# A change to a kernel

A Trainium2 kernel in raw Bass. Each change is traced through the code before it is run; then its result is given, and at the end why.

## The inputs

The reference program's inputs, by name, type and shape:

~~~text
x: float32 [2, 512, 128]
ctx_768: float32 [2, 154, 96]
g_xattn: float32 [1]
g_ffn: float32 [1]
L0_xattn_Wq: float32 [128, 128]
L0_xattn_bq: float32 [128]
L0_xattn_Wk: float32 [96, 128]
L0_xattn_bk: float32 [128]
L0_xattn_Wv: float32 [96, 128]
L0_xattn_bv: float32 [128]
L0_xattn_Wo: float32 [128, 128]
L0_xattn_bo: float32 [128]
L0_ffn_gate_w: float32 [128, 8]
L0_ffn_w1: float32 [8, 128, 512]
L0_ffn_b1: float32 [8, 512]
L0_ffn_w2: float32 [8, 512, 128]
L0_ffn_b2: float32 [8, 128]
~~~

## The kernel

This version passes the check below. Parts that the changes do not touch are left out, as marked.

~~~python
from contextlib import ExitStack
import concourse.bass as bass
from concourse import mybir
F32 = mybir.dt.float32
BF16 = mybir.dt.bfloat16
I32 = mybir.dt.int32
ALU = mybir.AluOpType
ACT = mybir.ActivationFunctionType
AX = mybir.AxisListType
P = 128
NB, NQ, C = 2, 512, 128
NK, CK = 154, 96
H, D = 16, 8
T = NB * NQ // P
TB = NQ // P
KL = NK - P
G, J = 4, 4
PR = H // 2
RB = 3
E, FF = 8, 512
FC = FF // P
NBLK = T + E - 1
ROW = 2 * C + 4
NPT = 6
STK = 96
NC = 6
KPART = (0, 1, 2, 0, 1, 0)
KW = NB * C + NB * C // 2
U, UT = 4, 2
UQ = UT * P
WARM = (13, 14)
AHEAD = 8
CH = (J + 1) * G
SCALE = float(D) ** -0.5
CLAMP = 1e4
LIMIT = 0.95 * CLAMP / SCALE
GD, GA, GP = 14, 4, 4
EPS = 1e-5
def plan():
    steps = [("warm", 0, PLAN["warm0"]), ("ctxT", 0, 0), ("xT", 0, 0), ("k", 0, 0), ("q", 0, 0), ("warm", 1, PLAN["warm1"]),
             ("kT", 0, 0), ("qT", 0, 0), ("kLT", 0, 0)]
    first = [("max", 0, k) for k in range(5 * UT)]
    first.insert(PLAN["xT1"], ("xT", 1, 0))
    first.append(("shift", 0, 0))
    first.insert(PLAN["q1"], ("q", 1, 0))
    first.insert(PLAN["warmat"], ("warm", 3, PLAN["warm3"]))
    steps += first
    at = {}
    def put(when, *step):
        at.setdefault(when, []).append(step)
    put(PLAN["qT1"], "qT", 1, 0)
    put(PLAN["v"], "v", 0, 0)
    for u in range(U):
        t0 = CH * u
        if u + 1 < U:
            put(t0 + CH + PLAN["spread"], "spread", u + 1, 0)
            for k in range(5 * UT):
                put(t0 + PLAN["max0"] + k * PLAN["maxn"] // 8, "max", u + 1, k)
            put(t0 + PLAN["shift"], "shift", u + 1, 0)
        if u + 2 < U:
            put(t0 + PLAN["q"], "q", u + 2, 0)
            put(t0 + PLAN["qT"], "qT", u + 2, 0)
        if u == 0:
            put(t0 + PLAN["kT"], "kT", 1, 0)
            put(t0 + PLAN["spread"], "spread", 0, 0)
        for g in range(G):
            full = 4 * ((5 * g + 4) // 4) + 3
            when = t0 + full + PLAN["pv"]
            put(when, "pv", u, g)
            put(when + PLAN["turn"], "turn", u, g)
        when += PLAN["turn"]
        for kind in ("back", "out", "norm", "normedT", "route"):
            if kind == "normedT" and u == U - 1:
                put(when, "check", u, 0)
            when += PLAN[kind]
            put(when, kind, u, 0)
            if kind == "out" and u == U - 1:
                put(when, "warm", 2, PLAN["warm2"])
    for n in range(max(at) + 1):
        if n < U * CH:
            steps.append(("score", n // CH, n % CH))
        steps += at.get(n, [])
    return steps
PLAN = {
    "max0": 1, "maxn": 12, "shift": 16, "spread": 3, "q": 3, "qT": 7, "kT": 4, "qT1": 1, "v": 0,
    "pv": 4, "turn": 4, "back": 5, "out": 4, "norm": 8, "normedT": 4, "route": 7,
    "xT1": 5, "norm1": 1, "q1": 12, "warmat": 11, "warm0": 11, "warm1": 10, "warm2": 2, "warm3": 3}
WIDE = ("ctxT", "xT", "kT", "qT", "shift")
RING = ("k", "q", "kLT", "v", "max", "turn", "back", "check", "out", "normedT", "route")
class Wide:
    def __init__(self, place, before):
        self.place, self.before, self.turn = place, before, None
def fillings(steps):
    last, count, open_, of = [0, 0], 0, None, {}
    held = [0, 0]
    def new():
        place = min((n for n in range(2) if open_ is None or n != open_[0].place), key=lambda n: held[n])
        return Wide(place, last[place])
    for s in steps:
        if s[0] in WIDE:
            w = new()
            count += 1
            w.turn = count
            last[w.place] = held[w.place] = count
            of[s] = [w]
        elif s[0] == "score":
            if open_ is None:
                open_ = [new(), 0]
                held[open_[0].place] = 10 ** 6
            of[s] = [(open_[0], open_[1])]
            open_[1] += 1
            if open_[1] == 4:
                count += 1
                open_[0].turn = count
                last[open_[0].place] = held[open_[0].place] = count
                open_ = None
    assert open_ is None
    return of
def program(nc, a, out):
    ctx = ExitStack()
    with ctx:
        def sb(name, shape, dt=F32):
            return ctx.enter_context(nc.sbuf_tensor(name, shape, dt))
        def sem(name):
            return ctx.enter_context(nc.semaphore(name))
# ... lines 126 to 136 left out
        iota_i = sb("iota_i", [P, P], I32); io = sb("iota", [P, P]); iob = sb("iota_b", [P, P], BF16)
        ip_i = sb("iota_p_i", [P, 1], I32); ip = sb("iota_p", [P, 1])
        rev = sb("rev", [P, E]); first = sb("first", [P, E]); one8 = sb("ones8", [P, E])
        hi128 = sb("multiples_of_128", [P, NBLK + 1])
        tri = sb("before", [P, P], BF16); ones = sb("ones", [P, P], BF16)
# ... lines 142 to 162 left out
        row = sb("row", [P, T, ROW])
        xn2, x2 = row[:, :, 0:C], row[:, :, C:2 * C]
        rows = nc.dram_tensor("rows", (T * P, ROW), F32, kind="Internal").ap()
# ... lines 166 to 172 left out
        base = sb("first_block", [P, E]); end = sb("block_end", [P, E])
        sl = sb("slot_of_expert", [P, T, E]); slot = sb("slot", [P, T])
        ge = sb("block_ge", [P, T, NBLK + 1]); hs = sb("block_number", [P, T]); lo = sb("slot_in_block", [P, T])
        olo = sb("slot_one_hot", [P, T, P], BF16); rhs = sb("block_one_hot", [P, T, 3, NBLK], BF16)
        tokf = sb("slot_token", [P, NBLK]); gi = sb("gather_index", [P, NBLK], I32)
        sif = sb("scatter_f", [P, NBLK]); si = sb("scatter_index", [P, NBLK], I32)
        bge = sb("block_past", [P, NBLK, E]); bef = sb("block_expert_f", [P, NBLK])
        be = sb("block_expert", [P, NBLK], I32); ub = sb("blocks_used", [P, 1], I32)
        b1 = sb("b1_T", [P, E * FC]); xgT = sb("gathered_T", [P, 2, P])
        xg = qT[:].rearrange("p r q -> p (r q)").bitcast(F32)[:, 0:NBLK * ROW].rearrange("p (i c) -> p i c", i=NBLK)
# ... lines 183 to 186 left out
        flat = pt[:].rearrange("p n c q -> p n (c q)")
# ... lines 188 to 193 left out
        gn = sb("numbers", [P, NB * H]); gnc = sb("numbers_count", [P, 1]); others = sb("others", [P, 1], I32)
        ring = [ctx.enter_context(nc.psum_tensor(f"ring{i}", [P, 512], F32)) for i in range(RB)]
        pa = [ctx.enter_context(nc.psum_tensor(f"wide{i}", [P, 1024], F32)) for i in range(2)]
        pv = ctx.enter_context(nc.psum_tensor("pv", [P, 512], F32))
# ... lines 198 to 207 left out
        dv = sem("dve_chain"); pl = sem("pool_chain")
# ... lines 209 to 211 left out
        ring_full = sem("ring_full"); ring_free = sem("ring_free")
# ... lines 213 to 216 left out
        le_ready = sem("le_ready"); weight_ready = sem("weight_ready"); rows_out = sem("rows_out")
        oh_ready = sem("oh_ready"); rank_ps = sem("rank_ps"); olo_ready = sem("olo_ready"); inv_ps = sem("inv_ps")
        index_ready = sem("index_ready"); expert_ready = sem("expert_ready")
# ... lines 220 to 227 left out
        again = [(kind, u, 1) for u in range(U) for kind in ("back", "out", "norm", "normedT", "route")]
# ... lines 229 to 236 left out
        freed = [sum(x[0] != "out" for x in ringed[:n + 1]) for n in range(len(ringed))]
        odd_known = freed[at_ring[("check", U - 1, 0)]]
        last_free = freed[at_ring[steps[-1]]]
        def wide_of(u, g):
            return turn_of[((J + 1) * (G * u + g) + J) // 4]
        def blocks_used(eng):
            eng.wait_ge(expert_ready, 2)
            return eng.value_load(ub[0:1, 0:1], min_val=T, max_val=NBLK)
        def for_block(eng, used, i, work):
            if i < T:
                work(i)
            elif i < NBLK:
                with eng.If(used > i):
                    work(i)
        block = ctx.enter_context(nc.Block())
        def stack_k(copy, b, c):
            for par in range(2):
                src = kp[:, KPART[c], b * C:(b + 1) * C].rearrange("p (n m) -> p n m", m=2 * D)
                own = slice(D * par, D * par + D)
                o = ks[:, b * PR:(b + 1) * PR, par, 16 * c:16 * c + 16]
                copy(o[:, :, own], src[:, :, own]).then_inc(ks_ready[b], 1)
        @block.sync
        def _(sp):
            xv = a["x"].rearrange("b (t p) c -> p (b t) c", p=P)
            sp.dma_start(x[:, 0:TB, :], xv[:, 0:TB, :]).then_inc(x_in[0], 16)
            sp.dma_start(wk[:], a["L0_xattn_Wk"]).then_inc(wk_in, 16)
            sp.dma_start(wq[:], a["L0_xattn_Wq"]).then_inc(wq_in, 16)
            sp.dma_start(bias[:, 1, :], a["L0_xattn_bk"].partition_broadcast(P)).then_inc(bk_in, 16)
            sp.dma_start(bias[:, 0, :], a["L0_xattn_bq"].partition_broadcast(P)).then_inc(bq_in, 16)
            sp.dma_start(x[:, TB:T, :], xv[:, TB:T, :]).then_inc(x_in[1], 16)
            sp.dma_start(wv[:], a["L0_xattn_Wv"]).then_inc(wv_in, 16)
            sp.dma_start(bias[:, 2, :], a["L0_xattn_bv"].partition_broadcast(P)).then_inc(bv_in, 16)
            sp.dma_start(gates[:, 0:1], a["g_xattn"].partition_broadcast(P)).then_inc(gates_in, 16)
            sp.dma_start(gates[:, 1:2], a["g_ffn"].partition_broadcast(P)).then_inc(gates_in, 16)
            sp.dma_start(bias[:, 3, :], a["L0_xattn_bo"].partition_broadcast(P)).then_inc(bo_in, 16)
            sp.dma_start(wo[:], a["L0_xattn_Wo"]).then_inc(wo_in, 16)
            sp.dma_start(gw[:], a["L0_ffn_gate_w"]).then_inc(gw_in, 16)
            sp.dma_start(b1r[:], a["L0_ffn_b1"].rearrange("e (c p) -> (e c) p", p=P)).then_inc(b1_in, 16)
            sp.dma_start(b2[:], a["L0_ffn_b2"].partition_broadcast(P)).then_inc(b2_in, 16)
            w1v = a["L0_ffn_w1"].rearrange("e d f -> d e f")
            w2v = a["L0_ffn_w2"].rearrange("e (c p) n -> p e c n", p=P)
            for h in range(2):
                es = slice(h * E // 2, (h + 1) * E // 2)
                sp.dma_start(w1[:, es, :], w1v[:, es, :]).then_inc(w1_in, 16)
                for e in range(h * E // 2, (h + 1) * E // 2):
                    sp.dma_start(w2[:, e], w2v[:, e]).then_inc(w2_in, 16)
            rv = rows.rearrange("(t p) c -> p t c", p=P)
            def rows_of(n):
                for u in range(U):
                    sp.wait_ge(weight_ready, U * n + u + 1)
                    sp.dma_start(rv[:, UT * u:UT * u + UT, :], row[:, UT * u:UT * u + UT, :]).then_inc(rows_out, 16)
            rows_of(0)
            sp.wait_ge(ring_free, odd_known)
            with sp.If(sp.value_load(odd[0:1, 0:1], min_val=0, max_val=P * P) > 0):
                sp.wait_ge(rows_out, 16 * U)
                rows_of(1)
# ... lines 293 to 301 left out
            def exponentials(s):
                u = s[1]
                act.wait_ge(ring_free, freed[at_ring[s]])
                ts = slice(UT * u, UT * u + UT)
                nc.scalar.activation(le[:, ts, :], ld[:, ts, :], ACT.Exp).then_inc(le_ready, 1)
# ... lines 307 to 383 left out
            def copy_turned(i):
                act.wait_ge(xgT_ps, i + 1)
                if i >= 2:
                    act.wait_ge(h_ps, i - 1)
                nc.scalar.activation(xgT[:, i % 2], turned[i % 2][:, 0:P], ACT.Copy).then_inc(xgT_ready, 1)
            def gelu(i):
                act.wait_ge(hb_ready, i + 1)
                if i >= 2:
                    act.wait_ge(y_ps, i - 1)
                nc.scalar.activation(hT[:, i % 2], hb[:, i % 2], ACT.Gelu).then_inc(hidden_ready, 1)
# ... lines 394 to 400 left out
        def _(pool):
# ... lines 402 to 424 left out
            def inverse_std(b):
                ts = slice(b * TB, (b + 1) * TB)
                pool.wait_ge(aggr, TB * (b + 1))
                nc.gpsimd.tensor_scalar(ve[:, ts], mv[:, ts, 1], EPS, None, ALU.add).then_inc(pl, 1)
                pool.wait_ge(pl, b + 1)
                pool.wait_ge(cleared_half, 1)
                nc.gpsimd.tensor_tensor(rstd[:, ts], ve[:, ts], mhalf[:, ts], ALU.pow).then_inc(rstd_ready, 1)
# ... lines 432 to 445 left out
            nc.gpsimd.memset(vL[:].rearrange("p b g j m -> p (b g j m)"), 0.0).then_inc(cleared_v, 1)
            nc.gpsimd.memset(row[:, :, 2 * C:], 0.0).then_inc(cleared_row, 1)
            pool.wait_ge(gates_ready, 1)
            pool.wait_ge(bo_in, 16)
            nc.gpsimd.tensor_scalar(bias[:, 3, :], bias[:, 3, :], tg[:, 0:1], None, ALU.mult).then_inc(xb_ready, 1)
            pool.wait_ge(xb_ready, 1)
            for b in range(NB):
                pool.wait_ge(x_in[b], 16)
                nc.gpsimd.tensor_tensor(xb[:, b * TB:(b + 1) * TB, :], x[:, b * TB:(b + 1) * TB, :],
                                        bias[:, 3:4, :].to_broadcast([P, TB, C]), ALU.add).then_inc(xb_ready, 1)
            nc.gpsimd.iota(iota_i[:], [[1, P]], base=0, channel_multiplier=0).then_inc(iotas, 1)
            nc.gpsimd.iota(ip_i[:], [[0, 1]], base=0, channel_multiplier=1).then_inc(iotas, 1)
            nc.gpsimd.memset(ones[:], 1.0).then_inc(iotas, 1)
            nc.gpsimd.memset(one8[:], 1.0).then_inc(iotas, 1)
            pool.wait_ge(iotas, 4)
            nc.gpsimd.tensor_copy(io[:], iota_i[:]).then_inc(consts2, 1)
            nc.gpsimd.tensor_copy(iob[:], iota_i[:]).then_inc(consts2, 1)
            nc.gpsimd.memset(base[:, 0:1], 0.0).then_inc(consts2, 1)
            nc.gpsimd.tensor_copy(ip[:], ip_i[:]).then_inc(consts2, 1)
            nc.gpsimd.affine_select(out=tri[:], in_=ones[:], compare_op=ALU.is_gt, fill=0.0, base=0,
                                    pattern=[[1, P]], channel_multiplier=-1).then_inc(consts2, 1)
            pool.wait_ge(consts2, 5)
            nc.gpsimd.tensor_scalar(rev[:], io[:, 0:E], -1.0, float(E), ALU.mult, ALU.add).then_inc(consts2, 1)
            nc.gpsimd.tensor_scalar(first[:], io[:, 0:E], 0.0, 0.5, ALU.is_equal, ALU.mult).then_inc(consts2, 1)
            nc.gpsimd.tensor_scalar(hi128[:], io[:, 0:NBLK + 1], float(P), None, ALU.mult).then_inc(consts2, 1)
            def inverse_std2(u, n):
                ts = slice(UT * u, UT * u + UT)
                pool.wait_ge(aggr2, UT * (U * n + u + 1))
                nc.gpsimd.tensor_scalar(ve2[:, ts], mv2[:, ts, 1], EPS, None, ALU.add).then_inc(pl, 1)
                pool.wait_ge(pl, NB + U * n + u + 1)
                nc.gpsimd.tensor_tensor(rstd2[:, ts], ve2[:, ts], mhalf[:, ts], ALU.pow).then_inc(rstd2_ready, 1)
            for u in range(U):
                inverse_std2(u, 0)
            pool.wait_ge(ring_free, odd_known)
            with pool.If(pool.value_load(odd[0:1, 0:1], min_val=0, max_val=P * P) > 0):
                for u in range(U):
                    inverse_std2(u, 1)
                pool.wait_ge(oh_ready, 2 * U)
                pool.wait_ge(rows_out, 2 * 16 * U)
            ov = out.rearrange("b q c -> (b q) c")
            pool.wait_ge(rows_out, 16 * U)
            pool.wait_ge(index_ready, 1)
            def gather(i):
                nc.gpsimd.indirect_dma_start(xg[:, i, :], None, rows[:],
                                             bass.IndirectOffsetOnAxis(ap=gi[:, i:i + 1], axis=0)).then_inc(gathered[i], 16)
            def scatter(i):
                pool.wait_ge(yo_ready, i + 1)
                nc.gpsimd.indirect_dma_start(ov, bass.IndirectOffsetOnAxis(ap=si[:, i:i + 1], axis=0),
                                             yo[:, i % 4, :], None, bounds_check=T * P - 1,
                                             oob_is_err=False).then_inc(scattered[i % 4], 16)
            for i in range(AHEAD):
                gather(i)
            used = blocks_used(pool)
            pool.wait_ge(index_ready, 2)
            for i in range(NBLK):
                for_block(pool, used, i, scatter)
                for_block(pool, used, i + AHEAD, gather)
            for i in range(NBLK):
                for_block(pool, used, i, lambda i: pool.wait_ge(scattered[i % 4], 16 * (i // 4 + 1)))
        @block.vector
        def _(dve):
            chain, is_odd = {"sem": dv, "count": 0}, []
            def link(ins):
                chain["count"] += 1
                ins.then_inc(chain["sem"], 1)
                dve.wait_ge(chain["sem"], chain["count"])
            def statistics(b):
                dve.wait_ge(x_in[b], 16)
                for t in range(b * TB, (b + 1) * TB):
                    last = nc.vector.bn_stats(st[:, t, :], x[:, t, :])
                link(last)
                for t in range(b * TB, (b + 1) * TB):
                    nc.vector.bn_aggr(mv[:, t, :], st[:, t, :]).then_inc(aggr, 1)
            def normalise(b):
                dve.wait_ge(rstd_ready, b + 1)
                for t in range(b * TB, (b + 1) * TB):
                    nc.vector.tensor_scalar(xn[:, t, :], x[:, t, :], mv[:, t, 0:1], rstd[:, t:t + 1],
                                            ALU.subtract, ALU.mult).then_inc(xn_ready, 1)
# ... lines 524 to 526 left out
            def step(s):
# ... lines 528 to 667 left out
                elif kind == "normedT":
                    dve.wait_ge(ring_full, r + 1)
                    nc.vector.tensor_copy(xn2T[:, u % 2], bank[:, 0:UQ]).then_inc(ring_free, 1)
                    if u == U - 1 and n == 0:
                        dve.wait_ge(ring_free, odd_known)
                        is_odd.append(dve.value_load(odd[0:1, 0:1], min_val=0, max_val=P * P))
                elif kind == "route":
                    ts = slice(UT * u, UT * u + UT)
                    dve.wait_ge(consts2, 8)
                    dve.wait_ge(ring_full, r + 1)
                    logits = bank[:, 0:UT * E].rearrange("p (t e) -> p t e", e=E)
                    link(nc.vector.tensor_reduce(lmax[:, ts], logits, AX.X, ALU.max))
                    nc.vector.tensor_tensor(ld[:, ts, :], logits, lmax[:, ts].unsqueeze(2).to_broadcast([P, UT, E]),
                                            ALU.subtract).then_inc(ring_free, 1)
                    dve.wait_ge(ring_free, freed[r])
                    link(nc.vector.scalar_tensor_tensor(eq[:, ts, :], ld[:, ts, :], 0.0,
                                                        rev[:].unsqueeze(1).to_broadcast([P, UT, E]), ALU.is_equal, ALU.mult))
# ... lines 685 to 687 left out
                    nc.vector.tensor_tensor(oh[:, ts, :], eq[:, ts, :], em[:, ts].unsqueeze(2).to_broadcast([P, UT, E]),
                                            ALU.is_equal).then_inc(oh_ready, 1)
                    dve.wait_ge(le_ready, U * n + u + 1)
                    link(nc.vector.tensor_reduce(ls[:, ts], le[:, ts, :], AX.X, ALU.add))
                    link(nc.vector.reciprocal(lr[:, ts], ls[:, ts]))
                    dve.wait_ge(cleared_row, 1)
                    nc.vector.tensor_scalar(row[:, ts, 2 * C], lr[:, ts], tg[:, 1:2], None, ALU.mult).then_inc(weight_ready, 1)
            for s in steps:
                step(s)
            with dve.If(is_odd[0] > 0):
                chain["sem"], chain["count"], before = gp_link, 0, chain["count"]
# ... lines 699 to 703 left out
                        def then(ins):
                            done[0] += 1
                            ins.then_inc(gp_dve, 1)
                            dve.wait_ge(gp_dve, h * GD + (b * H * GD + done[0]))
# ... lines 708 to 731 left out
                with dve.If(dve.value_load(others[0:1, 0:1], min_val=0, max_val=P * NB * H * TB * NK) > 0):
                    for t in range(T):
                        nc.vector.tensor_copy(xn[:, t, :], ring[0][:, (t // TB) * C:(t // TB) * C + C]).then_inc(gp_out, 1)
                    dve.wait_ge(gp_out, T)
                nc.vector.tensor_copy(gm[:, 0:1], gnc[:]).then_inc(gp_link, 1)
                chain["count"] += 1
                dve.wait_ge(rows_out, 16 * U)
                for s in again:
                    step(s)
                chain["sem"], chain["count"] = dv, before
            dve.wait_ge(rank_ps, 1)
            cnt = pv[:, T * E:T * E + E]
            dve.wait_ge(oh_ready, U)
# ... lines 745 to 747 left out
            link(nc.vector.tensor_tensor_scan(base[:, 1:E], one8[:, 1:E], nb[:, 0:E - 1], 0.0, ALU.mult, ALU.add))
            link(nc.vector.scalar_tensor_tensor(sl[:], base[:].unsqueeze(1).to_broadcast([P, T, E]), float(P),
                                                pv[:, 0:T * E].rearrange("p (t e) -> p t e", e=E), ALU.mult, ALU.add))
            link(nc.vector.tensor_tensor(sl[:], sl[:], oh[:], ALU.mult))
            link(nc.vector.tensor_reduce(slot[:], sl[:], AX.X, ALU.add))
            link(nc.vector.tensor_tensor(ge[:], slot[:].unsqueeze(2).to_broadcast([P, T, NBLK + 1]),
                                    hi128[:].unsqueeze(1).to_broadcast([P, T, NBLK + 1]), ALU.is_ge))
            link(nc.vector.tensor_reduce(hs[:], ge[:, :, 1:], AX.X, ALU.add))
            link(nc.vector.scalar_tensor_tensor(lo[:], hs[:], -float(P), slot[:], ALU.mult, ALU.add))
            for t in range(T):
                nc.vector.tensor_scalar(olo[:, t, :], iob[:], lo[:, t:t + 1], None, ALU.is_equal).then_inc(olo_ready, 1)
            link(nc.vector.tensor_tensor(rhs[:, :, 0, :], ge[:, :, 0:NBLK], ge[:, :, 1:NBLK + 1], ALU.subtract))
            nc.vector.tensor_scalar(rhs[:, :, 1, :], rhs[:, :, 0, :], ip[:], None, ALU.mult).then_inc(olo_ready, 1)
            nc.vector.tensor_tensor(rhs[:, :, 2, :], rhs[:, :, 0, :], hi128[:, 0:T].unsqueeze(2).to_broadcast([P, T, NBLK]),
                                    ALU.mult).then_inc(olo_ready, 1)
            link(nc.vector.tensor_tensor(end[:], base[:], nb[:], ALU.add))
            link(nc.vector.tensor_tensor(bge[:], io[:, 0:NBLK].unsqueeze(2).to_broadcast([P, NBLK, E]),
                                         end[:].unsqueeze(1).to_broadcast([P, NBLK, E]), ALU.is_ge))
            link(nc.vector.tensor_reduce(bef[:], bge[:], AX.X, ALU.add))
            nc.vector.tensor_scalar(be[:], bef[:], float(E - 1), None, ALU.min).then_inc(expert_ready, 1)
            nc.vector.tensor_copy(ub[:], end[:, E - 1:E]).then_inc(expert_ready, 1)
            dve.wait_ge(inv_ps, 1)
            inv = ring[1][:, 0:3 * NBLK].rearrange("p (a i) -> p a i", a=3)
            link(nc.vector.tensor_reduce(tokf[:], inv[:, 1:3].rearrange("p a i -> p i a"), AX.X, ALU.add))
            nc.vector.tensor_copy(gi[:], tokf[:]).then_inc(index_ready, 1)
            link(nc.vector.scalar_tensor_tensor(sif[:], inv[:, 0], -float(2 * T * P), tokf[:], ALU.mult, ALU.add))
            nc.vector.tensor_scalar(si[:], sif[:], float(2 * T * P), None, ALU.add).then_inc(index_ready, 1)
            dve.wait_ge(b1_ps, 1)
            nc.vector.tensor_copy(b1[:], ring[0][:, 0:E * FC]).then_inc(b1_ready, 1)
            dve.wait_ge(b1_ready, 1)
            dve.wait_ge(w1_in, 32)
            dve.wait_ge(b2_in, 16)
            dve.wait_ge(expert_ready, 2)
            ex = {}
            def load_expert(i):
                if i < NBLK:
                    ex[i] = nc.vector.value_load(be[0:1, i:i + 1], min_val=0, max_val=E - 1)
            def weights(i):
                if i >= 2:
                    dve.wait_ge(h_ps, i - 1)
                src = w1[:].rearrange("d e f -> d (e f)")[:, bass.ds(ex[i] * FF, FF)]
                nc.vector.tensor_copy(w1c[:, i % 2, :], src).then_inc(w1c_ready, 1)
            def finish(i):
                dve.wait_ge(y_ps, i + 1)
                bsl = b2[:].rearrange("p e c -> p (e c)")[:, bass.ds(ex[i] * C, C)]
                nc.vector.tensor_tensor(yb[:, i % 2, :], ring[i % 2][:, 0:C], bsl, ALU.add).then_inc(y_read, 1)
                dve.wait_ge(y_read, i + 1)
                if i >= 4:
                    dve.wait_ge(scattered[i % 4], 16 * (i // 4))
                g = xg[:, i, :]
                nc.vector.scalar_tensor_tensor(yo[:, i % 4, :], yb[:, i % 2, :], g[:, 2 * C:2 * C + 1], g[:, C:2 * C],
                                               ALU.mult, ALU.add).then_inc(yo_ready, 1)
            def biased(i):
                dve.wait_ge(h_ps, i + 1)
                if i >= 2:
                    dve.wait_ge(hidden_ready, i - 1)
                bb = b1[:, bass.ds(ex[i] * FC, FC)].unsqueeze(2).to_broadcast([P, FC, P])
                nc.vector.tensor_tensor(hb[:, i % 2].rearrange("p (c q) -> p c q", c=FC),
                                        pa[i % 2][:, 0:FF].rearrange("p (c q) -> p c q", c=FC), bb, ALU.add).then_inc(hb_ready, 1)
# ... lines 807 to 818 left out
        def _(pe):
            def stay_warm(where, n):
                for _ in range(n):
                    nc.tensor.matmul(where[:, 0:512], zb[:], zb[:].unsqueeze(1).to_broadcast([P, 4, P]), start=True, stop=True)
            pvs, is_odd = [0], []
            def step(s):
# ... lines 825 to 985 left out
                elif kind == "route":
                    if u == U - 1 and n == 0:
                        pe.wait_ge(ring_free, odd_known)
                        is_odd.append(pe.value_load(odd[0:1, 0:1], min_val=0, max_val=P * P))
                    pe.wait_ge(ring_free, freed[at_ring[("normedT", u, n)]])
                    pe.wait_ge(gw_in, 16)
                    for t in range(UT):
                        last = nc.tensor.matmul(bank[:, t * E:(t + 1) * E], xn2T[:, u % 2, t * P:(t + 1) * P], gw[:],
                                                start=True, stop=True)
                    last.then_inc(ring_full, 1)
            for s in steps:
                step(s)
            with pe.If(is_odd[0] > 0):
                pe.wait_ge(oT_ready, U * G)
                pe.wait_ge(ring_free, last_free)
                pe.wait_ge(gp_mean, 1)
                for b in range(NB):
# ... lines 1003 to 1042 left out
                pe.wait_ge(oh_ready, 2 * U)
            pe.wait_ge(oT_ready, U * G)
            pe.wait_ge(consts2, 8)
            pe.wait_ge(oh_ready, U)
            flat = oh[:].rearrange("p t e -> p (t e)")
            nc.tensor.matmul(pv[:, 0:T * E], tri[:], flat, start=True, stop=False, skip_group_check=True)
            for d in range(1, T):
                nc.tensor.matmul(pv[:, d * E:T * E], ones[:], flat[:, 0:(T - d) * E], start=False, stop=True,
                                 skip_group_check=True)
            for t in range(T):
                last = nc.tensor.matmul(pv[:, T * E:T * E + E], ones[:], flat[:, t * E:(t + 1) * E], start=False, stop=True,
                                        skip_group_check=True)
            last.then_inc(rank_ps, 1)
            pe.wait_ge(b1_in, 16)
            pe.wait_ge(ring_free, last_free)
            nc.tensor.transpose(ring[0][:, 0:E * FC], b1r[:], idf[0:E * FC, 0:E * FC]).then_inc(b1_ps, 1)
            stay_warm(pa[0], WARM[0])
            pe.wait_ge(olo_ready, T + 2)
            for t in range(T):
                last = nc.tensor.matmul(ring[1][:, 0:3 * NBLK], olo[:, t, :], rhs[:, t].rearrange("p a i -> p (a i)"),
                                        start=(t == 0), stop=(t == T - 1))
            last.then_inc(inv_ps, 1)
            stay_warm(pa[0], WARM[1])
            pe.wait_ge(index_ready, 1)
            pe.wait_ge(b1_ready, 1)
            pe.wait_ge(w2_in, 16 * E)
            pe.wait_ge(expert_ready, 2)
            def turn_rows(i):
                pe.wait_ge(gathered[i], 16)
                if i >= 2:
                    pe.wait_ge(xgT_ready, i - 1)
                nc.tensor.transpose(turned[i % 2][:, 0:P], xg[:, i, 0:C], idf[:]).then_inc(xgT_ps, 1)
            def first_half(i):
                pe.wait_ge(xgT_ready, i + 1)
                pe.wait_ge(w1c_ready, i + 1)
                if i >= 2:
                    pe.wait_ge(hb_ready, i - 1)
                for c in range(FC):
                    last = nc.tensor.matmul(pa[i % 2][:, c * P:(c + 1) * P], w1c[:, i % 2, c * P:(c + 1) * P], xgT[:, i % 2],
                                            start=True, stop=True)
                last.then_inc(h_ps, 1)
            def second_half(i):
                e = nc.tensor.value_load(be[0:1, i:i + 1], min_val=0, max_val=E - 1)
                pe.wait_ge(hidden_ready, i + 1)
                if i >= 2:
                    pe.wait_ge(y_read, i - 1)
                for c in range(FC):
                    last = nc.tensor.matmul(ring[i % 2][:, 0:C], hT[:, i % 2, c * P:(c + 1) * P],
                                            w2f[:, bass.ds(e * (FC * C) + c * C, C)], start=(c == 0), stop=(c == FC - 1))
                last.then_inc(y_ps, 1)
# ... lines 1093 to 1103 left out
NAMES = ["x", "ctx_768", "g_xattn", "g_ffn", "L0_xattn_Wq", "L0_xattn_bq", "L0_xattn_Wk", "L0_xattn_bk",
         "L0_xattn_Wv", "L0_xattn_bv", "L0_xattn_Wo", "L0_xattn_bo", "L0_ffn_gate_w", "L0_ffn_w1",
         "L0_ffn_b1", "L0_ffn_w2", "L0_ffn_b2"]
def kernel(**inputs):
# ... lines 1108 to 1112 left out
    for name in NAMES:
        arr = np.ascontiguousarray(inputs[name])
        arrays[f"in_{name}"] = arr
        a[name] = nc.dram_tensor(f"in_{name}", arr.shape, mybir.dt.from_np(arr.dtype), kind="ExternalInput").ap()
    out = nc.dram_tensor("out_x", (NB, NQ, C), F32, kind="ExternalOutput").ap()
# ... lines 1118 to 1121 left out
~~~

## The check

Each version is built for the chip and then run in the instruction-level simulator with its race detector on. The run must end, and the outputs must be finite and agree with the reference within bounds. A version can fail by a data race, a semaphore race, a deadlock, NaN or inf, wrong values, a read of memory that it has not written, or a refusal by the build. The simulator fills memory that was never written with NaN and refuses most reads of bytes that still belong to an earlier tile. The race detector takes semaphore waits and drains, with what follows from them, as order. Queue order serves between TensorE's matmuls and transposes, except in the row-tile case below; on another engine it does not order a compute instruction's write after an earlier compute instruction's read, whatever the distance. It also counts as data races, when nothing orders them, two engines on one PSUM bank and 32-partition quadrant, reads included; two matmuls from different row tiles of one tiling mode into one bank and quadrant; and two Pool instructions in which different Q7 cores both read or both write the same 16 partitions, the cores being counted from each operand's start partition. A wait on an engine's compute instruction covers its earlier compute instructions. Most reads of SBUF or PSUM bytes last written under another tensor's name are refused, padding included.

## Change 1, to the kernel above

~~~diff
--- before.py
+++ after.py
@@ -29,7 +29,8 @@
 U, UT = 4, 2
 UQ = UT * P
 WARM = (13, 14)
-AHEAD = 8
+CAP = T * P
+FILLS = 4
 CH = (J + 1) * G
 SCALE = float(D) ** -0.5
 CLAMP = 1e4
@@ -69,7 +70,7 @@
             put(when, "pv", u, g)
             put(when + PLAN["turn"], "turn", u, g)
         when += PLAN["turn"]
-        for kind in ("back", "out", "norm", "normedT", "route"):
+        for kind in ("back", "out", "norm", "normedT", "route", "rank"):
             if kind == "normedT" and u == U - 1:
                 put(when, "check", u, 0)
             when += PLAN[kind]
@@ -83,10 +84,10 @@
     return steps
 PLAN = {
     "max0": 1, "maxn": 12, "shift": 16, "spread": 3, "q": 3, "qT": 7, "kT": 4, "qT1": 1, "v": 0,
-    "pv": 4, "turn": 4, "back": 5, "out": 4, "norm": 8, "normedT": 4, "route": 7,
+    "pv": 4, "turn": 4, "back": 5, "out": 4, "norm": 8, "normedT": 4, "route": 7, "rank": 3,
     "xT1": 5, "norm1": 1, "q1": 12, "warmat": 11, "warm0": 11, "warm1": 10, "warm2": 2, "warm3": 3}
 WIDE = ("ctxT", "xT", "kT", "qT", "shift")
-RING = ("k", "q", "kLT", "v", "max", "turn", "back", "check", "out", "normedT", "route")
+RING = ("k", "q", "kLT", "v", "max", "turn", "back", "check", "out", "normedT", "route", "rank")
 class Wide:
     def __init__(self, place, before):
         self.place, self.before, self.turn = place, before, None
@@ -134,8 +135,7 @@
         idf = sb("ident_f", [P, P]); idb = sb("ident_b", [P, P], BF16)
         lmask = sb("left_mask", [P, J])
         mhalf = sb("minus_half", [P, T]); warm = sb("warm", [P, 2])
-        iota_i = sb("iota_i", [P, P], I32); io = sb("iota", [P, P]); iob = sb("iota_b", [P, P], BF16)
-        ip_i = sb("iota_p_i", [P, 1], I32); ip = sb("iota_p", [P, 1])
+        iota_i = sb("iota_i", [P, P], I32); io = sb("iota", [P, P]);
         rev = sb("rev", [P, E]); first = sb("first", [P, E]); one8 = sb("ones8", [P, E])
         hi128 = sb("multiples_of_128", [P, NBLK + 1])
         tri = sb("before", [P, P], BF16); ones = sb("ones", [P, P], BF16)
@@ -162,7 +162,8 @@
         tg = sb("tanh_gates", [P, 2]); xb = sb("x_plus_bias", [P, T, C])
         row = sb("row", [P, T, ROW])
         xn2, x2 = row[:, :, 0:C], row[:, :, C:2 * C]
-        rows = nc.dram_tensor("rows", (T * P, ROW), F32, kind="Internal").ap()
+        table = nc.dram_tensor("table", (E * CAP, ROW), F32, kind="Internal").ap()
+        nobody = sb("empty_row", [P, ROW]); eoff = sb("expert_offset", [P, UT, E], BF16)
         st2 = sb("bn_stats2", [P, T, 6]); mv2 = sb("mean_var2", [P, T, 2])
         ve2 = sb("var_eps2", [P, T]); rstd2 = sb("rstd2", [P, T])
         xn2T = sb("x2_normed_T", [P, 2, UQ])
@@ -170,12 +171,9 @@
         ls = sb("exp_sum", [P, T]); lr = sb("exp_sum_recip", [P, T])
         eq = sb("is_max", [P, T, E]); em = sb("best", [P, T]); oh = sb("one_hot", [P, T, E], BF16)
         nbk = sb("blocks_gt", [P, E, T]); nb = sb("blocks", [P, E])
-        base = sb("first_block", [P, E]); end = sb("block_end", [P, E])
-        sl = sb("slot_of_expert", [P, T, E]); slot = sb("slot", [P, T])
-        ge = sb("block_ge", [P, T, NBLK + 1]); hs = sb("block_number", [P, T]); lo = sb("slot_in_block", [P, T])
-        olo = sb("slot_one_hot", [P, T, P], BF16); rhs = sb("block_one_hot", [P, T, 3, NBLK], BF16)
-        tokf = sb("slot_token", [P, NBLK]); gi = sb("gather_index", [P, NBLK], I32)
-        sif = sb("scatter_f", [P, NBLK]); si = sb("scatter_index", [P, NBLK], I32)
+        end = sb("block_end", [P, E]); gap = sb("rows_past", [P, E])
+        sl = sb("slot_of_expert", [P, T, E]); slot = sb("slot", [P, T], I32)
+        skip = sb("rows_before", [P, NBLK, E]); r0f = sb("first_row_f", [P, NBLK]); r0 = sb("first_row", [P, NBLK], I32)
         bge = sb("block_past", [P, NBLK, E]); bef = sb("block_expert_f", [P, NBLK])
         be = sb("block_expert", [P, NBLK], I32); ub = sb("blocks_used", [P, 1], I32)
         b1 = sb("b1_T", [P, E * FC]); xgT = sb("gathered_T", [P, 2, P])
@@ -205,6 +203,7 @@
         cleared_cx = sem("cleared_cx"); cleared_half = sem("cleared_half"); cleared_ksL = sem("cleared_ksL")
         cleared_ks = sem("cleared_ks"); cleared_qs = sem("cleared_qs"); cleared_v = sem("cleared_v")
         cleared_ms = sem("cleared_ms"); cleared_row = sem("cleared_row")
+        empty_row = sem("empty_row"); filled = sem("filled"); placed = sem("placed"); slot_ready = sem("slot_ready")
         dv = sem("dve_chain"); pl = sem("pool_chain")
         aggr = sem("aggr"); rstd_ready = sem("rstd_ready"); xn_ready = sem("xn_ready"); cT_ready = sem("cT_ready")
         qs_base = sem("qs_base"); qs_equal = sem("qs_equal"); qT_begun = sem("qT_begun"); kparts_ready = sem("kparts_ready")
@@ -214,9 +213,9 @@
         shift_ready = sem("shift_ready"); shift_spread = sem("shift_spread"); tally_ready = sem("tally_ready")
         xb_ready = sem("xb_ready"); x2_ready = sem("x2_ready")
         aggr2 = sem("aggr2"); rstd2_ready = sem("rstd2_ready"); xn2_ready = sem("xn2_ready")
-        le_ready = sem("le_ready"); weight_ready = sem("weight_ready"); rows_out = sem("rows_out")
-        oh_ready = sem("oh_ready"); rank_ps = sem("rank_ps"); olo_ready = sem("olo_ready"); inv_ps = sem("inv_ps")
-        index_ready = sem("index_ready"); expert_ready = sem("expert_ready")
+        le_ready = sem("le_ready"); weight_ready = sem("weight_ready")
+        oh_ready = sem("oh_ready"); count_ps = sem("count_ps")
+        first_row = sem("first_row"); expert_ready = sem("expert_ready")
         gp_dve = sem("general_dve"); gp_pe = sem("general_pe"); gp_act = sem("general_act")
         gp_link = sem("general_link"); gp_mean = sem("general_mean"); gp_out = sem("general_out")
         b1_ps = sem("b1_ps"); b1_ready = sem("b1_ready"); gathered = [sem(f"gathered{i}") for i in range(NBLK)]
@@ -225,7 +224,7 @@
         y_ps = sem("y_ps"); y_read = sem("y_read"); yo_ready = sem("yo_ready")
         scattered = [sem(f"scattered{i}") for i in range(4)]
         steps = plan()
-        again = [(kind, u, 1) for u in range(U) for kind in ("back", "out", "norm", "normedT", "route")]
+        again = [(kind, u, 1) for u in range(U) for kind in ("back", "out", "norm", "normedT", "route", "rank")]
         ringed = [s for s in steps + again if s[0] in RING]
         fills = fillings(steps)
         exps = {}
@@ -280,16 +279,22 @@
                 sp.dma_start(w1[:, es, :], w1v[:, es, :]).then_inc(w1_in, 16)
                 for e in range(h * E // 2, (h + 1) * E // 2):
                     sp.dma_start(w2[:, e], w2v[:, e]).then_inc(w2_in, 16)
-            rv = rows.rearrange("(t p) c -> p t c", p=P)
-            def rows_of(n):
-                for u in range(U):
-                    sp.wait_ge(weight_ready, U * n + u + 1)
-                    sp.dma_start(rv[:, UT * u:UT * u + UT, :], row[:, UT * u:UT * u + UT, :]).then_inc(rows_out, 16)
-            rows_of(0)
+            tv = table.rearrange("(k n p) c -> k p n c", p=P, k=FILLS)
+            def fill():
+                for k in range(FILLS):
+                    sp.dma_start(tv[k], nobody[:].unsqueeze(1).to_broadcast([P, E * T // FILLS, ROW])).then_inc(filled, 16)
+            sp.wait_ge(empty_row, 2)
+            fill()
             sp.wait_ge(ring_free, odd_known)
             with sp.If(sp.value_load(odd[0:1, 0:1], min_val=0, max_val=P * P) > 0):
-                sp.wait_ge(rows_out, 16 * U)
-                rows_of(1)
+                sp.wait_ge(placed, 16 * T)
+                fill()
+                sp.wait_ge(placed, 2 * 16 * T)
+            sp.wait_ge(placed, 16 * T)
+            sp.wait_ge(first_row, 1)
+            for i in range(NBLK):
+                at = sp.value_load(r0[0:1, i:i + 1], min_val=0, max_val=E * CAP - P)
+                sp.dma_start(xg[:, i, :], table[bass.ds(at, P), :]).then_inc(gathered[i], 16)
         @block.scalar
         def _(act):
             cv = a["ctx_768"]
@@ -445,6 +450,11 @@
             nc.gpsimd.memset(v[:].rearrange("p b h m -> p (b h m)"), 0.0).then_inc(cleared_v, 1)
             nc.gpsimd.memset(vL[:].rearrange("p b g j m -> p (b g j m)"), 0.0).then_inc(cleared_v, 1)
             nc.gpsimd.memset(row[:, :, 2 * C:], 0.0).then_inc(cleared_row, 1)
+            nc.gpsimd.memset(nobody[:], 0.0).then_inc(empty_row, 1)
+            pool.wait_ge(empty_row, 1)
+            nc.gpsimd.memset(nobody[:].bitcast(I32)[:, 2 * C + 1:2 * C + 2], 4 * CAP).then_inc(empty_row, 1)
+            pool.wait_ge(cleared_row, 1)
+            nc.gpsimd.iota(row[:].bitcast(I32)[:, :, 2 * C + 1], [[P, T]], base=0, channel_multiplier=1).then_inc(cleared_row, 1)
             pool.wait_ge(gates_ready, 1)
             pool.wait_ge(bo_in, 16)
             nc.gpsimd.tensor_scalar(bias[:, 3, :], bias[:, 3, :], tg[:, 0:1], None, ALU.mult).then_inc(xb_ready, 1)
@@ -454,17 +464,16 @@
                 nc.gpsimd.tensor_tensor(xb[:, b * TB:(b + 1) * TB, :], x[:, b * TB:(b + 1) * TB, :],
                                         bias[:, 3:4, :].to_broadcast([P, TB, C]), ALU.add).then_inc(xb_ready, 1)
             nc.gpsimd.iota(iota_i[:], [[1, P]], base=0, channel_multiplier=0).then_inc(iotas, 1)
-            nc.gpsimd.iota(ip_i[:], [[0, 1]], base=0, channel_multiplier=1).then_inc(iotas, 1)
+            nc.gpsimd.memset(eoff[:], 0.0).then_inc(iotas, 1)
             nc.gpsimd.memset(ones[:], 1.0).then_inc(iotas, 1)
             nc.gpsimd.memset(one8[:], 1.0).then_inc(iotas, 1)
             pool.wait_ge(iotas, 4)
             nc.gpsimd.tensor_copy(io[:], iota_i[:]).then_inc(consts2, 1)
-            nc.gpsimd.tensor_copy(iob[:], iota_i[:]).then_inc(consts2, 1)
-            nc.gpsimd.memset(base[:, 0:1], 0.0).then_inc(consts2, 1)
-            nc.gpsimd.tensor_copy(ip[:], ip_i[:]).then_inc(consts2, 1)
+            nc.gpsimd.tensor_scalar(eoff[0:1], iota_i[0:1, 0:E].unsqueeze(1).to_broadcast([1, UT, E]), float(CAP), None,
+                                    ALU.mult).then_inc(consts2, 1)
             nc.gpsimd.affine_select(out=tri[:], in_=ones[:], compare_op=ALU.is_gt, fill=0.0, base=0,
                                     pattern=[[1, P]], channel_multiplier=-1).then_inc(consts2, 1)
-            pool.wait_ge(consts2, 5)
+            pool.wait_ge(consts2, 3)
             nc.gpsimd.tensor_scalar(rev[:], io[:, 0:E], -1.0, float(E), ALU.mult, ALU.add).then_inc(consts2, 1)
             nc.gpsimd.tensor_scalar(first[:], io[:, 0:E], 0.0, 0.5, ALU.is_equal, ALU.mult).then_inc(consts2, 1)
             nc.gpsimd.tensor_scalar(hi128[:], io[:, 0:NBLK + 1], float(P), None, ALU.mult).then_inc(consts2, 1)
@@ -474,32 +483,33 @@
                 nc.gpsimd.tensor_scalar(ve2[:, ts], mv2[:, ts, 1], EPS, None, ALU.add).then_inc(pl, 1)
                 pool.wait_ge(pl, NB + U * n + u + 1)
                 nc.gpsimd.tensor_tensor(rstd2[:, ts], ve2[:, ts], mhalf[:, ts], ALU.pow).then_inc(rstd2_ready, 1)
+            def place(u, n):
+                pool.wait_ge(weight_ready, U * n + u + 1)
+                pool.wait_ge(slot_ready, U * n + u + 1)
+                for t in range(UT * u, UT * u + UT):
+                    nc.gpsimd.indirect_dma_start(table[:], bass.IndirectOffsetOnAxis(ap=slot[:, t:t + 1], axis=0),
+                                                 row[:, t, :], None).then_inc(placed, 16)
+            pool.wait_ge(filled, 16 * FILLS)
             for u in range(U):
                 inverse_std2(u, 0)
+                place(u, 0)
             pool.wait_ge(ring_free, odd_known)
             with pool.If(pool.value_load(odd[0:1, 0:1], min_val=0, max_val=P * P) > 0):
+                pool.wait_ge(filled, 2 * 16 * FILLS)
                 for u in range(U):
                     inverse_std2(u, 1)
-                pool.wait_ge(oh_ready, 2 * U)
-                pool.wait_ge(rows_out, 2 * 16 * U)
+                    place(u, 1)
             ov = out.rearrange("b q c -> (b q) c")
-            pool.wait_ge(rows_out, 16 * U)
-            pool.wait_ge(index_ready, 1)
-            def gather(i):
-                nc.gpsimd.indirect_dma_start(xg[:, i, :], None, rows[:],
-                                             bass.IndirectOffsetOnAxis(ap=gi[:, i:i + 1], axis=0)).then_inc(gathered[i], 16)
             def scatter(i):
+                pool.wait_ge(gathered[i], 16)
                 pool.wait_ge(yo_ready, i + 1)
-                nc.gpsimd.indirect_dma_start(ov, bass.IndirectOffsetOnAxis(ap=si[:, i:i + 1], axis=0),
+                who = xg[:, i, :].bitcast(I32)[:, 2 * C + 1:2 * C + 2]
+                nc.gpsimd.indirect_dma_start(ov, bass.IndirectOffsetOnAxis(ap=who, axis=0),
                                              yo[:, i % 4, :], None, bounds_check=T * P - 1,
                                              oob_is_err=False).then_inc(scattered[i % 4], 16)
-            for i in range(AHEAD):
-                gather(i)
             used = blocks_used(pool)
-            pool.wait_ge(index_ready, 2)
             for i in range(NBLK):
                 for_block(pool, used, i, scatter)
-                for_block(pool, used, i + AHEAD, gather)
             for i in range(NBLK):
                 for_block(pool, used, i, lambda i: pool.wait_ge(scattered[i % 4], 16 * (i // 4 + 1)))
         @block.vector
@@ -673,7 +683,7 @@
                         is_odd.append(dve.value_load(odd[0:1, 0:1], min_val=0, max_val=P * P))
                 elif kind == "route":
                     ts = slice(UT * u, UT * u + UT)
-                    dve.wait_ge(consts2, 8)
+                    dve.wait_ge(consts2, 6)
                     dve.wait_ge(ring_full, r + 1)
                     logits = bank[:, 0:UT * E].rearrange("p (t e) -> p t e", e=E)
                     link(nc.vector.tensor_reduce(lmax[:, ts], logits, AX.X, ALU.max))
@@ -690,8 +700,16 @@
                     dve.wait_ge(le_ready, U * n + u + 1)
                     link(nc.vector.tensor_reduce(ls[:, ts], le[:, ts, :], AX.X, ALU.add))
                     link(nc.vector.reciprocal(lr[:, ts], ls[:, ts]))
-                    dve.wait_ge(cleared_row, 1)
+                    dve.wait_ge(cleared_row, 2)
                     nc.vector.tensor_scalar(row[:, ts, 2 * C], lr[:, ts], tg[:, 1:2], None, ALU.mult).then_inc(weight_ready, 1)
+                elif kind == "rank":
+                    ts = slice(UT * u, UT * u + UT)
+                    dve.wait_ge(ring_full, r + 1)
+                    nc.vector.tensor_tensor(sl[:, ts, :], bank[:, 0:UT * E].rearrange("p (t e) -> p t e", e=E), oh[:, ts, :],
+                                            ALU.mult).then_inc(ring_free, 1)
+                    dve.wait_ge(ring_free, freed[r])
+                    with nc.allow_low_precision("whole numbers below 8192"):
+                        nc.vector.tensor_reduce(slot[:, ts], sl[:, ts, :], AX.X, ALU.add).then_inc(slot_ready, 1)
             for s in steps:
                 step(s)
             with dve.If(is_odd[0] > 0):
@@ -735,43 +753,27 @@
                     dve.wait_ge(gp_out, T)
                 nc.vector.tensor_copy(gm[:, 0:1], gnc[:]).then_inc(gp_link, 1)
                 chain["count"] += 1
-                dve.wait_ge(rows_out, 16 * U)
+                dve.wait_ge(placed, 16 * T)
                 for s in again:
                     step(s)
+                dve.wait_ge(count_ps, 2)
                 chain["sem"], chain["count"] = dv, before
-            dve.wait_ge(rank_ps, 1)
-            cnt = pv[:, T * E:T * E + E]
-            dve.wait_ge(oh_ready, U)
+            dve.wait_ge(count_ps, 1)
+            cnt = pv[:, 0:E]
             link(nc.vector.tensor_tensor(nbk[:], cnt.unsqueeze(2).to_broadcast([P, E, T]),
                                          hi128[:, 0:T].unsqueeze(1).to_broadcast([P, E, T]), ALU.is_gt))
             link(nc.vector.tensor_reduce(nb[:], nbk[:], AX.X, ALU.add))
-            link(nc.vector.tensor_tensor_scan(base[:, 1:E], one8[:, 1:E], nb[:, 0:E - 1], 0.0, ALU.mult, ALU.add))
-            link(nc.vector.scalar_tensor_tensor(sl[:], base[:].unsqueeze(1).to_broadcast([P, T, E]), float(P),
-                                                pv[:, 0:T * E].rearrange("p (t e) -> p t e", e=E), ALU.mult, ALU.add))
-            link(nc.vector.tensor_tensor(sl[:], sl[:], oh[:], ALU.mult))
-            link(nc.vector.tensor_reduce(slot[:], sl[:], AX.X, ALU.add))
-            link(nc.vector.tensor_tensor(ge[:], slot[:].unsqueeze(2).to_broadcast([P, T, NBLK + 1]),
-                                    hi128[:].unsqueeze(1).to_broadcast([P, T, NBLK + 1]), ALU.is_ge))
-            link(nc.vector.tensor_reduce(hs[:], ge[:, :, 1:], AX.X, ALU.add))
-            link(nc.vector.scalar_tensor_tensor(lo[:], hs[:], -float(P), slot[:], ALU.mult, ALU.add))
-            for t in range(T):
-                nc.vector.tensor_scalar(olo[:, t, :], iob[:], lo[:, t:t + 1], None, ALU.is_equal).then_inc(olo_ready, 1)
-            link(nc.vector.tensor_tensor(rhs[:, :, 0, :], ge[:, :, 0:NBLK], ge[:, :, 1:NBLK + 1], ALU.subtract))
-            nc.vector.tensor_scalar(rhs[:, :, 1, :], rhs[:, :, 0, :], ip[:], None, ALU.mult).then_inc(olo_ready, 1)
-            nc.vector.tensor_tensor(rhs[:, :, 2, :], rhs[:, :, 0, :], hi128[:, 0:T].unsqueeze(2).to_broadcast([P, T, NBLK]),
-                                    ALU.mult).then_inc(olo_ready, 1)
-            link(nc.vector.tensor_tensor(end[:], base[:], nb[:], ALU.add))
+            nc.vector.tensor_scalar(gap[:], nb[:], -float(P), float(CAP), ALU.mult, ALU.add)
+            link(nc.vector.tensor_tensor_scan(end[:], one8[:], nb[:], 0.0, ALU.mult, ALU.add))
+            nc.vector.tensor_copy(ub[:], end[:, E - 1:E]).then_inc(expert_ready, 1)
             link(nc.vector.tensor_tensor(bge[:], io[:, 0:NBLK].unsqueeze(2).to_broadcast([P, NBLK, E]),
                                          end[:].unsqueeze(1).to_broadcast([P, NBLK, E]), ALU.is_ge))
+            link(nc.vector.tensor_tensor(skip[:], bge[:], gap[:].unsqueeze(1).to_broadcast([P, NBLK, E]), ALU.mult))
+            link(nc.vector.tensor_reduce(r0f[:], skip[:], AX.X, ALU.add))
+            link(nc.vector.tensor_tensor(r0f[:], r0f[:], hi128[:, 0:NBLK], ALU.add))
+            nc.vector.tensor_scalar(r0[:], r0f[:], float(E * CAP - P), None, ALU.min).then_inc(first_row, 1)
             link(nc.vector.tensor_reduce(bef[:], bge[:], AX.X, ALU.add))
             nc.vector.tensor_scalar(be[:], bef[:], float(E - 1), None, ALU.min).then_inc(expert_ready, 1)
-            nc.vector.tensor_copy(ub[:], end[:, E - 1:E]).then_inc(expert_ready, 1)
-            dve.wait_ge(inv_ps, 1)
-            inv = ring[1][:, 0:3 * NBLK].rearrange("p (a i) -> p a i", a=3)
-            link(nc.vector.tensor_reduce(tokf[:], inv[:, 1:3].rearrange("p a i -> p i a"), AX.X, ALU.add))
-            nc.vector.tensor_copy(gi[:], tokf[:]).then_inc(index_ready, 1)
-            link(nc.vector.scalar_tensor_tensor(sif[:], inv[:, 0], -float(2 * T * P), tokf[:], ALU.mult, ALU.add))
-            nc.vector.tensor_scalar(si[:], sif[:], float(2 * T * P), None, ALU.add).then_inc(index_ready, 1)
             dve.wait_ge(b1_ps, 1)
             nc.vector.tensor_copy(b1[:], ring[0][:, 0:E * FC]).then_inc(b1_ready, 1)
             dve.wait_ge(b1_ready, 1)
@@ -993,6 +995,25 @@
                         last = nc.tensor.matmul(bank[:, t * E:(t + 1) * E], xn2T[:, u % 2, t * P:(t + 1) * P], gw[:],
                                                 start=True, stop=True)
                     last.then_inc(ring_full, 1)
+                elif kind == "rank":
+                    t0 = UT * u
+                    own = bank[:, 0:UT * E]
+                    pe.wait_ge(consts2, 6)
+                    nc.tensor.matmul(own, ones[:], eoff[:].rearrange("p t e -> p (t e)"), start=True, stop=False,
+                                     skip_group_check=True)
+                    for t in range(t0):
+                        nc.tensor.matmul(own, ones[:], oh[:, t:t + 1, :].to_broadcast([P, UT, E]), start=False,
+                                         stop=True, skip_group_check=True)
+                    pe.wait_ge(oh_ready, U * n + u + 1)
+                    nc.tensor.matmul(own[:, E:], ones[:], oh[:, t0, :], start=False, stop=True, skip_group_check=True)
+                    nc.tensor.matmul(own, tri[:], oh[:, t0:t0 + UT, :].rearrange("p t e -> p (t e)"), start=False, stop=True,
+                                     skip_group_check=True).then_inc(ring_full, 1)
+                    if u == U - 1:
+                        pe.wait_ge(oT_ready, U * G)
+                        for t in range(T):
+                            last = nc.tensor.matmul(pv[:, 0:E], ones[:], oh[:, t, :], start=(t == 0), stop=True,
+                                                    skip_group_check=True)
+                        last.then_inc(count_ps, 1)
             for s in steps:
                 step(s)
             with pe.If(is_odd[0] > 0):
@@ -1040,30 +1061,10 @@
                 pe.wait_ge(gp_link, 4)
                 for s in again:
                     step(s)
-                pe.wait_ge(oh_ready, 2 * U)
-            pe.wait_ge(oT_ready, U * G)
-            pe.wait_ge(consts2, 8)
-            pe.wait_ge(oh_ready, U)
-            flat = oh[:].rearrange("p t e -> p (t e)")
-            nc.tensor.matmul(pv[:, 0:T * E], tri[:], flat, start=True, stop=False, skip_group_check=True)
-            for d in range(1, T):
-                nc.tensor.matmul(pv[:, d * E:T * E], ones[:], flat[:, 0:(T - d) * E], start=False, stop=True,
-                                 skip_group_check=True)
-            for t in range(T):
-                last = nc.tensor.matmul(pv[:, T * E:T * E + E], ones[:], flat[:, t * E:(t + 1) * E], start=False, stop=True,
-                                        skip_group_check=True)
-            last.then_inc(rank_ps, 1)
             pe.wait_ge(b1_in, 16)
             pe.wait_ge(ring_free, last_free)
             nc.tensor.transpose(ring[0][:, 0:E * FC], b1r[:], idf[0:E * FC, 0:E * FC]).then_inc(b1_ps, 1)
-            stay_warm(pa[0], WARM[0])
-            pe.wait_ge(olo_ready, T + 2)
-            for t in range(T):
-                last = nc.tensor.matmul(ring[1][:, 0:3 * NBLK], olo[:, t, :], rhs[:, t].rearrange("p a i -> p (a i)"),
-                                        start=(t == 0), stop=(t == T - 1))
-            last.then_inc(inv_ps, 1)
-            stay_warm(pa[0], WARM[1])
-            pe.wait_ge(index_ready, 1)
+            stay_warm(pa[0], WARM[0] + WARM[1])
             pe.wait_ge(b1_ready, 1)
             pe.wait_ge(w2_in, 16 * E)
             pe.wait_ge(expert_ready, 2)
~~~

### Trace

1. Hunks in order. `AHEAD` goes; `CAP` = T*P = 1024 and `FILLS` = 4 arrive. A ring step `rank` follows `route` in `plan`, `RING` and `again`. `iob`, `ip`, `base`, `ge`, `hs`, `lo`, `olo`, `rhs`, `tokf`, `gi`, `sif`, `si` go. `table` (8192 rows of 260), `nobody`, `eoff`, `gap`, `skip`, `r0f`, `r0` and an I32 `slot` arrive. Semaphores: five go, six come. SP fills the table and loads each block into `xg`. Pool sets up the empty row, token numbers and `eoff`, then places rows. DVE gains `rank` and a shorter index part. PE gains `rank` and counts, and loses the rank and inverse matmuls.

2. Constants. Is `consts2` consistent? Increments are `io`, `eoff`, `tri` (3), then `rev`, `first`, `hi128` (6); the waits are 3 and 6. `iotas` gets `iota_i`, `eoff` memset, `ones`, `one8` = 4, before `eoff[0:1]` is rewritten. `eoff` holds 1024*e up to 7168, exact in bf16 with three significant bits. It starts at partition 0, so the Pool cores own the same partitions in both writes. Matched.

3. Empty row and token. `nobody` is cleared, `pool.wait_ge(empty_row, 1)`, then column 257 gets 4096; SP waits `empty_row` 2. `row` columns 256 to 259 are cleared, `cleared_row` 1 is waited, then iota writes 128t+p into column 257. Out row (b*4+t)*128+p agrees with that number. DVE waits `cleared_row` 2 before column 256, and `weight_ready` carries this back to Pool's DMA, so the scatter cannot read `row` before the iota lands.

4. Fill. `tv` has k=4, p=128, n=16: 8192 rows. The source is `nobody` broadcast to [128,16,260], since E*T//FILLS = 16. A source may repeat. The four DMAs share `filled`, and Pool waits for 64, the complete sum. Every row of `table` is thus written before any is placed or read.

5. PE `rank`. For u=0: `own` starts as ones x `eoff` = 1024e; no earlier tiles; after `oh_ready` 1, columns 8 to 15 gain tile 0's counts, then `tri` adds those with smaller p. For u=2, t=0..3 are added to both halves; these were ready at `oh_ready` 2, which the preceding rank step waited for. For u=3, t=0..5 likewise. The first matmul has start=True over all 16 columns, so later ones accumulate. The broadcast moving operand [128,2,8] matches 16 output columns, the same form as in `stay_warm`. Slots come out as 1024e + rank.

6. DVE `rank`. The product goes to `sl` with `ring_free`, `dve.wait_ge(ring_free, freed[r])` closes the read-after-write, and the reduce to I32 sits under `allow_low_precision`. Values stay below 8192, exact. `r` and `bank` come from left-out lines.

7. Can Pool deadlock, now that `place(u)` stands between `inverse_std2(u)` and `inverse_std2(u+1)`? For u=0: pv 23, turn 27, back 32, out 36, norm 44, normedT 48, route 55, rank 58. For u=1 norm is at 64. So rank 0 precedes norm 1 on PE and DVE; each later unit shifts by 20. In `again` each unit's rank precedes the next unit's norm. PE's new `oh_ready` wait is met before DVE waits for `le_ready`, so PE does not depend on ACT there. ACT's order is left out.

8. Ring accounting. `steps[-1]` becomes ("rank",3,0) at 118, in RING, so `last_free` covers the final read. In the odd branch PE lost `pe.wait_ge(oh_ready, 2 * U)`; does the b1 transpose into ring[0] meet a late DVE read? Ring steps: q 4, k, kLT, v 3, max 40, turn 16, back 4, check 1, out 4, normedT 4, route 4, rank 4 = 84; with `again` 20 more. The last rank is index 103, ring[1] under a modulo-3 rotation; the last route is 102, ring[0], and its read is finished before the `oh_ready` 8 that PE's rank awaits. ring[1] is next written after `expert_ready` 2, which DVE raises later. The rotation itself is unseen, but nothing printed conflicts.

9. Counts in `pv`. After `oT_ready` U*G, eight matmuls write `pv[:, 0:E]`, start on t=0, then `count_ps`. DVE waits 1, and in the odd branch 2 beforehand. `pv` was under the same `oT_ready` wait earlier. PE next waits `expert_ready` 2, past DVE's read of `cnt`, so any reuse in the FFN is ordered.

10. Block index. `gap` has no link of its own, but the linked scan after it is waited, and a wait on a compute instruction covers earlier compute instructions of that engine. `end` is the inclusive sum. For block i of expert e, `skip` sums to 1024e - 128*start, plus 128i: row 1024e + 128*(i-start). An unused block yields 8192 or more and is clipped to 8064 = E*CAP-P, inside the table and inside `max_val`. `r0f` in place is elementwise and linked on both sides. `hi128[:, 0:NBLK]` is 15 of 16 columns. `expert_ready` still reaches 2 with both `ub` and `be` done.

11. SP loads. `xg` lies over `qT`. What orders these DMA writes after PE's reads of `qT`? SP waits `placed` 128; Pool placed unit 3 after `slot_ready` 4; DVE raised it after `ring_full` from rank 3, which follows every score matmul on PE. In the odd branch SP waits 256. All eight scatters count on `placed` and only the full sum is awaited, so mixing of partial DMA increments does not matter. The reads of `table` are ordered by the same wait. The destination keeps the name `qT`.

12. Odd branch rewrites. The second fill waits `placed` 128, Pool waits `filled` 128, DVE waits `placed` 128 before touching `row` and `slot`. Each old reader is finished.

13. Final scatter. Pool waits `gathered[i]`, then uses column 257 of `xg` as index. Empty rows hold 4096, beyond `bounds_check` 1023, and are dropped with `oob_is_err=False`. Rows to `table` are unique per slot, and real tokens in `out` are unique. DVE's and PE's reads of `xg` follow PE's own `gathered` wait. Loads for unused blocks are never awaited, but nothing reads or rewrites them.

14. Removed waits. `rows_out`, `olo_ready`, `inv_ps`, `index_ready` lose all their printed users. `stay_warm` on `pa[0]` keeps the `oT_ready` and `ring_free` waits before it. SBUF falls: `olo` 2048 and `rhs` 720 bytes alone exceed the added 1040 + 480 + small tiles. Semaphores grow by one.

15. Weighing. No printed line yields a fault. The riskiest new access is SP's write of `xg` over `qT`; `sp.wait_ge(placed, 16 * T)` closes it through Pool, DVE and PE. Remaining doubt lies in unseen ring and ACT code, and in the builder's view of the dynamic DRAM slice. A pass is expected.

Verdict before the run: it passes the check (chance of passing: 76 in 100).

### Result

The version failed with a semaphore race.

~~~text
SemaphoreRace: The program ends on core 0 but no engine of the core is ordered after these semaphore increments. Wait for each on core 0 before the program ends (a plain Pool drain also waits for Pool's own DMAs):
  semaphore $191 gathered12: SP (I-285) (incremented it to 16)
  semaphore $192 gathered13: SP (I-299) (incremented it to 16)
  semaphore $193 gathered14: SP (I-313) (incremented it to 16)
~~~

## Trying a fix

The message names three increments by SP: `gathered12`, `gathered13` and `gathered14` each reach 16, and no engine is ordered after them when the program ends. They come from the added SP loop, which issues `sp.dma_start(xg[:, i, :], ...)` for all NBLK = T + E - 1 = 15 blocks without a condition. Pool's new wait sits in `scatter`, which `for_block` runs from block T = 8 up only under `used > i`. With 12 blocks used, blocks 12 to 14 are loaded but not scattered; PE's wait in `turn_rows` is likely guarded likewise. Step 13 saw the missing waits and dismissed them. The old gathers stood under `for_block`, so none ran unused. A repair can wait for every load issued, for any count. SP can do this after its unconditional loop, without `ub` or branches.

~~~diff
--- before.py
+++ after.py
@@ -296,4 +296,6 @@
                 at = sp.value_load(r0[0:1, i:i + 1], min_val=0, max_val=E * CAP - P)
                 sp.dma_start(xg[:, i, :], table[bass.ds(at, P), :]).then_inc(gathered[i], 16)
+            for i in range(NBLK):
+                sp.wait_ge(gathered[i], 16)
         @block.scalar
         def _(act):
~~~

SP now waits for 16 on all fifteen semaphores after issuing all fifteen loads, so the three named increments are ordered before its end. Each semaphore has one producer and reaches exactly 16, and the loads depend only on waits SP has passed, so no deadlock arises. `filled`, `placed`, `first_row`, `slot_ready` and `count_ps` already have full waits. What remains is a fault hidden behind this one, such as wrong values; the slot and row arithmetic holds, so a pass is likely. Chance of passing: 90 in 100.

The patched version passed the check.

The pass confirms that the waits remove the reported race; the patched version was not run on a chip. The patch cures the fault; its waits for blocks 0 to 7 repeat order that their consumers already give. SP gives up only an end before its loads land. "The old gathers stood under `for_block`" is false for blocks 0 to 7: they came from the plain `for i in range(AHEAD):`. The guard on PE's wait is a guess, marked "likely".

## Why change 1 failed

The check requires some engine to be ordered after every DMA's increment before the program ends; the rule comes from the message itself. Before the change, gathers for blocks 0 to 7 were unconditional but their blocks are always used, and `for_block(pool, used, i + AHEAD, gather)` issued later ones under the same condition as Pool's scatter.

The bytes of the unused loads are read by nobody. The Trainium skill's page on DMA makes the full 16 the only proof of landing; whether a load outstanding at the program's end does harm on a chip is unclear, and the failing version was not run on one.

The trace in hindsight. Step 13 assumed that an increment matters only through the bytes it guards. The semaphore was never followed to the program's end, although the check lists a semaphore race among its failures.

Step 10 had even computed the clipped row for an unused block, so unused loads were known to be issued. Setting SP's plain loop beside the condition around Pool's `scatter` would have shown the mismatch.

Step 14 listed semaphores that lost their users, but did not pair each new increment with a wait on every branch. Step 15 then wrongly concluded that no printed line yields a fault. Steps 5 and 10, on the slot and row arithmetic, hold.

To carry over. When a DMA moves from a conditional issue to an unconditional one, check that on the path where its consumer is skipped some engine still waits for its full increment before the program ends.
